# A change to a kernel

A Trainium2 kernel in raw Bass. Each change is traced through the code before it is run; then its result is given, and at the end why.

## The kernel

This version passes the check below. Parts that the changes do not touch are left out, as marked.

~~~python
import numpy as np
from contextlib import ExitStack
import concourse.bass as bass
from concourse import mybir
from concourse.alu_op_type import AluOpType as ALU
F32 = mybir.dt.float32
F16 = mybir.dt.float16
BF16 = mybir.dt.bfloat16
I32 = mybir.dt.int32
ACT = mybir.ActivationFunctionType
AX_X = mybir.AxisListType.X
P = 128
LANE_BITS = 7
# ... lines 14 to 19 left out
ROW_BITS = 13
COL_BITS = 13
# ... lines 22 to 26 left out
    def __init__(self, eng, sem, base=0):
        self.eng, self.sem, self.base, self.n = eng, sem, base, 0
    def step(self, ins):
        ins.then_inc(self.sem, 1)
        self.n += 1
        return self.base + self.n
    def wait(self, value=None):
        self.eng.wait_ge(self.sem, self.base + self.n if value is None else value)
    def enter(self, r, per_round):
        self.before, self.per_round = self.base + self.n, per_round
        self.base, self.n = self.before + r * per_round, 0
    def leave(self, rounds):
        assert self.n == self.per_round, (self.n, self.per_round)
        self.base, self.n = self.before + rounds * self.per_round, 0
class Semaphores:
    def __init__(self, nc):
        self.nc, self.held = nc, []
    def new(self, name):
        self.held.append(self.nc.alloc_semaphore(name))
        return self.held[-1]
# ... lines 47 to 51 left out
SLOTS = 1 << (SLOT_BITS - LANE_BITS)
# ... lines 53 to 71 left out
    whole = buf[:, :]
# ... lines 73 to 75 left out
    runs = runs_of([b for b in src_lay if b not in (a, d, held)], src_lay, dst_lay)
    s_at, d_at = (src_lay[held] * value, dst_lay[held] * value) if fixed else (0, 0)
    sa, da = src_lay[a], dst_lay[a]
    turn, up, down, first, second = [], [], [], 0, da
# ... lines 80 to 82 left out
        first, second = da, 0
# ... lines 84 to 89 left out
SHORT, LONG = 9, SLOT_BITS - 9
class Sort:
    def __init__(self, nc, sems, q, ctx, tag, edges, key_dram, val_dram, n_nodes, c, psum):
        def sb(name, s, dt=F32):
            return ctx.enter_context(nc.sbuf_tensor(f"{tag}_{name}", s, dt))
        def sem(name):
            return sems.new(f"{tag}_{name}")
        self.rows = max(p for p in range(1, P + 1) if edges % p == 0 and edges // p <= SLOTS)
        self.cols = edges // self.rows
        assert edges // self.rows <= SLOTS
        self.key_dram, self.val_dram, self.n_nodes, self.c = key_dram, val_dram, n_nodes, c
        self.key, self.val = sb("key", [self.rows, self.cols], I32), sb("val", [self.rows, self.cols], I32)
        self.buf = [sb("code", [P, SLOTS]), sb("spare", [P, SLOTS])]
        self.half = sb("half", [P, SLOTS // 2])
        self.psum = psum
        self.q, self.s_load, self.s_x = q, sem("load"), sem("x")
        self.s_over, self.s_back, self.s_turned, self.s_half = sem("over"), sem("back"), sem("turned"), sem("half")
# ... lines 107 to 111 left out
        key, val = self.key[:, :], self.val[:, :]
        q = self.q
        q.eng = v
# ... lines 115 to 128 left out
    def short_levels(self, v, levels, after=None):
# ... lines 130 to 184 left out
    def turn_over(self, pe, n):
        pe.wait_ge(self.s_over, n + 1)
        for at in range(8):
# ... lines 188 to 209 left out
class RunIndex:
    def __init__(self, nc, ctx, tag, J, n_tiles):
        def sb(name, s, dt=F32):
            return ctx.enter_context(nc.sbuf_tensor(f"{tag}_{name}", s, dt))
        T = n_tiles
        self.J, self.T = J, T
        self.col, self.newrun = sb("col", [P, J], I32), sb("newrun", [P, J], BF16)
# ... lines 217 to 307 stand in the diff
        q = self.q
        q.eng = v
# ... lines 310 to 321 stand in the diff
        q.step(v.tensor_copy(x.last_row[:, :], self.rowf[:, J - 1:J]))
        do(v.tensor_scalar(x.newrun[:, 1:J], self.same[:, 1:J], -BIG, None, ALU.mult))
        q.step(v.tensor_copy(x.row0_idx[:, :], x.first_row[:, :]))
        do(v.tensor_scalar(self.same[:, :], self.rowf, x.first_row[:, 0:1], None, ALU.is_equal))
        do(v.tensor_reduce(self.n_first, self.same[:, :], AX_X, ALU.add))
        do(v.scalar_tensor_tensor(out=self.fix, in0=c["part_id"][:, 0:1], scalar=float(J), in1=self.n_first,
# ... lines 328 to 336 stand in the diff
        q.wait()
class Spread:
    def __init__(self, nc, sems, q, ctx, tag, runs, own, own_table):
        def sb(name, s, dt=F32):
            return ctx.enter_context(nc.sbuf_tensor(f"{tag}_{name}", s, dt))
        def sem(name):
            return sems.new(f"{tag}_{name}")
        J = runs.J
        self.runs, self.own, self.own_table, self.J, self.q = runs, own, own_table, J, q
        self.starts = nc.dram_tensor(f"{tag}_starts", [P * J, HEADS], F32, kind="Internal").ap()
        self.seed, self.row0 = sb("seed", [P, J, HEADS]), sb("row0", [P, HEADS])
        self.s_clear, self.s_zero = sem("clear"), sem("starts_zero")
        self.s_set, self.s_row0, self.s_seed = sem("starts_set"), sem("row0"), sem("seed")
# ... lines 350 to 358 left out
        g.indirect_dma_start(self.starts, bass.IndirectOffsetOnAxis(ap=self.runs.start_idx[:, t:t + 1], axis=0),
                             self.own[:, t, :], None, bounds_check=P * self.J - 1, oob_is_err=False)\
            .then_inc(self.s_set, 16)
    def first_rows(self, g):
        g.wait_ge(self.s_clear, 2)
        g.indirect_dma_start(self.row0[:, :], None, self.own_table,
                             bass.IndirectOffsetOnAxis(ap=self.runs.row0_idx[:, 0:1], axis=0),
                             bounds_check=self.runs.T * P - 1, oob_is_err=False).then_inc(self.s_row0, 16)
    def sync(self, sp):
        sp.wait_ge(self.s_zero, 16)
        sp.wait_ge(self.s_set, 16 * self.runs.T)
# ... lines 370 to 372 left out
        q.eng = v
# ... lines 374 to 380 left out
class Attend:
    RING = 3
    def __init__(self, nc, top, q, ctx, tag, runs, own_edge, carry, table, D, unit, dve_heads, picked):
        def sb(name, s, dt=F32):
            return ctx.enter_context(nc.sbuf_tensor(f"{tag}_{name}", s, dt))
        def sem(name):
            return top.new(f"{tag}_{name}")
        J, U, W = runs.J, unit, D + 2 * HEADS
        assert J % U == 0
        self.runs, self.own_edge, self.table, self.D, self.U, self.W, self.J = runs, own_edge, table, D, U, W, J
# ... lines 391 to 397 left out
        self.s_rows = [sem(f"rows{i}") for i in range(self.RING)]
# ... lines 399 to 401 left out
    def gpsimd(self, g):
        U, TW = self.U, self.D + HEADS
# ... lines 404 to 411 left out
    def sync(self, sp):
        U = self.U
# ... lines 414 to 424 left out
        q.eng = v
# ... lines 426 to 429 left out
        U, D, F, W, runs, q = self.U, self.D, self.F, self.W, self.runs, self.q
        rows, z = self.ring[u % self.RING], u % self.RING
        high, prior = self.high[u % 2], self.high[1 - u % 2]
        new = runs.newrun[:, u * U:(u + 1) * U]
# ... lines 434 to 440 left out
        q.step(v.scalar_tensor_tensor(out=self.score[:, :, :], in0=self.score[:, :, :], scalar=SLOPE,
                                      in1=self.score[:, :, :], op0=ALU.mult, op1=ALU.max))
# ... lines 443 to 458 left out
        n, step = self.dve_heads, max(1, 1024 // (self.dve_heads * F))
# ... lines 460 to 499 left out
        def sb(name, s, dt=F32):
            return ctx.enter_context(nc.sbuf_tensor(f"pick_{name}", s, dt))
        def sem(name):
            return ctx.enter_context(nc.semaphore(f"pick_{name}"))
        self.units, self.U, self.D, self.T = runs.J // unit, unit, D, runs.T
        self.q, self.runs, self.rows, self.att_dram, self.c = q, runs, rows, att_dram, c
        last = self.units - 1
# ... lines 507 to 509 left out
        self.counts = [sum(many for w, _, many in self.stretches if w == u) for u in range(self.units)]
        self.n, self.chunks = sum(self.counts), len(self.chunk)
        self.early = (last - 1) * self.PER_UNIT
        self.G, S = -(-self.T // self.SPAN), self.SPAN
# ... lines 514 to 516 left out
        self.lane, self.att, self.first = kept[:, n:n + self.G], kept[:, n + self.G:n + self.G + D], sb("first", [P, 16], F16)
        hot = self.G * self.COLS * P // 2
        self.hot = [spare[:, z * hot:(z + 1) * hot].bitcast(BF16).rearrange("p (g e) -> p g e", g=self.G) for z in range(2)]
        at = 2 * hot + 2 * S * D
        self.prod = spare[:, 2 * hot:at].rearrange("p (k d s) -> p k d s", k=2, s=S)
        self.code = spare[:, 0:n]
        self.whole, self.node, self.group, self.step = [spare[:, hot + i * n:hot + (i + 1) * n] for i in range(4)]
        self.codes = [codes, spare[:, at:at + P].bitcast(F16)]
        self.ps_node = ctx.enter_context(nc.psum_tensor("pick_node", [P, 512], F32))
        self.ps_rows = [ctx.enter_context(nc.psum_tensor(f"pick_rows{i}", [P, 512], F32)) for i in range(self.BANKS)]
        self.s_att, self.s_code, self.s_turned, self.s_codes = sem("att"), sem("code"), sem("turned"), sem("codes")
        self.s_table, self.s_node, self.s_hot = sem("table"), sem("node"), sem("hot")
# ... lines 529 to 532 left out
        q, n, U, T, D, S, G = self.q, self.n, self.U, self.T, self.D, self.SPAN, self.G
        q.eng = v
        def do(ins):
            q.step(ins)
            q.wait()
        col = self.runs.col[:, :].rearrange("p (u k) -> p u k", k=U)
        whole, node = self.whole.bitcast(I32), self.node.bitcast(I32)
        for to, shift, mask in ((whole, LANE_BITS, (1 << (COL_BITS - LANE_BITS)) - 1), (node, 0, P - 1)):
# ... lines 541 to 556 left out
        q.step(v.scalar_tensor_tensor(out=self.tile[:, :], in0=self.group, scalar=-float(S), in1=self.tile[:, :],
                                      op0=ALU.mult, op1=ALU.add))
        q.step(v.scalar_tensor_tensor(out=self.code, in0=self.group, scalar=float(P), in1=self.code,
                                      op0=ALU.mult, op1=ALU.add))
        for codes in self.codes:
# ... lines 562 to 564 left out
            q.step(v.tensor_scalar(self.lane[:, g:g + 1], self.c["part_id"][:, :], float(g * P), None, ALU.add))
        q.wait()
        v.sem_inc(self.s_code, 1)
        rest = spare[:, 0:G * D * S].rearrange("p (g d s) -> p g d s", g=G, s=S)
# ... lines 569 to 574 left out
        for part in range(3):
# ... lines 576 to 599 left out
        for i, rows in enumerate((self.ROUND, self.n % self.ROUND)):
# ... lines 601 to 609 left out
        G, per = self.G, self.ROUND // self.COLS
# ... lines 611 to 615 left out
        S, G, D = self.SPAN, self.G, self.D
# ... lines 617 to 624 left out
        G, per, first = self.G, self.ROUND // self.COLS, rounds * (self.ROUND // self.COLS)
# ... lines 626 to 634 left out
    def hots(self, v, chunk):
        v.wait_ge(self.s_node, chunk + 1)
        for g in range(self.G):
            v.tensor_scalar(self.hot[chunk % 2][:, g, :], self.ps_node[:, :], self.lane[:, g:g + 1], None, ALU.is_equal)\
                .then_inc(self.s_hot, 1)
    def vector(self, v, att, chunk):
        q, S, D = self.q, self.SPAN, self.D
        q.eng = v
        if chunk + 1 < self.chunks:
            self.hots(v, chunk + 1)
        u, first, many, i = self.chunk[chunk]
        rows = att.ring[u % att.RING]
        if i == 0 and u >= att.RING:
            v.wait_ge(att.s_stored[u % att.RING], 16 * (u // att.RING))
        tiles = self.c["iota16"][:, 0:S].unsqueeze(1).to_broadcast([P, D, S])
# ... lines 650 to 672 left out
    def __init__(self, nc, top, q, ctx, tag, runs, att, acc, c, space, psum=None, stored=()):
        def sb(name, s, dt=F32):
            return ctx.enter_context(nc.sbuf_tensor(f"{tag}_{name}", s, dt))
        def sem(name):
            return top.new(f"{tag}_{name}")
# ... lines 678 to 722 left out
        def do(ins):
            q.step(ins)
            q.wait()
# ... lines 726 to 790 left out
        def sb(name, s, dt=F32):
            return ctx.enter_context(nc.sbuf_tensor(f"{tag}_{name}", s, dt))
        def sem(name):
            return sems.new(f"{tag}_{name}")
# ... lines 795 to 883 left out
    def __init__(self, nc, sems, q, ctx, c, x_dram, w_dram, own_dram, far_dram, own, table, own_table):
        sb, sem = self.tiles(nc, ctx, sems, "np1", q, c, x_dram, w_dram, own_dram, far_dram, own.shape[1])
        def ps(name):
            return ctx.enter_context(nc.psum_tensor(f"np1_{name}", [P, 512], F32))
        self.own, self.table, self.own_table = own, table, own_table
        self.xnT, self.rows = sb("xnT", [P, 2, self.K, P]), sb("rows", [P, 2, BATCH, self.D + HEADS])
        self.psT, self.psH = [ps(f"psT{i}") for i in range(2)], [ps(f"psH{i}") for i in range(2)]
        self.s_tab, self.s_own = [sem("tab0"), sem("tab1")], sem("own_tab")
# ... lines 892 to 945 left out
    def __init__(self, nc, sems, q, ctx, c, col, x_dram, x_mid, w_dram, own_dram, far_dram, xnT, rows, table, own_table):
        sb, sem = self.tiles(nc, ctx, sems, "mid", q, c, x_dram, w_dram, own_dram, far_dram, col.runs.T)
        def ps(name):
            return ctx.enter_context(nc.psum_tensor(f"mid_{name}", [P, 512], F32))
        self.col, self.acc, self.x_mid = col, col.acc, x_mid
        self.xnT, self.rows, self.table, self.own_table = xnT, rows, table, own_table
        self.recip = sb("recip", [P, self.T, HEADS])
        self.psT, self.psH = [ps(f"psT{i}") for i in range(2)], [ps(f"psH{i}") for i in range(2)]
        self.s_added, self.s_mid, self.s_tab = sem("added"), sem("stored"), sem("table")
# ... lines 955 to 1033 left out
class Experts:
# ... lines 1035 to 1041 left out
        def sb(name, s, dt=F32):
            return ctx.enter_context(nc.sbuf_tensor(f"ffn_{name}", s, dt))
        def sem(name):
            return ctx.enter_context(nc.semaphore(f"ffn_{name}"))
# ... lines 1046 to 1127 left out
    def vector(self, v, r, e):
        E, BT = self.E, self.BT
# ... lines 1130 to 1139 left out
class Mix:
    R = 3
    def __init__(self, nc, ctx, gates, ffn, x, space, x_dram, out_dram):
        E, rows, DIM = ffn.products.shape
        self.T, self.E, self.DIM, self.N = rows // P, E, DIM, out_dram.shape[0]
        self.gate, self.products, self.x_dram, self.out_dram, self.x = gates.gate, ffn.products, x_dram, out_dram, x
        def sem(name):
            return ctx.enter_context(nc.semaphore(f"mix_{name}"))
        B, size = BATCH, BATCH * E * DIM
        self.batches, self.per = self.T // B, E * B
        assert self.T % B == 0
        self.ring = [space[:, z * size:(z + 1) * size].rearrange("p (t e d) -> p t e d", t=B, e=E) for z in range(self.R)]
        self.s_in, self.s_v, self.s_out = sem("in"), sem("v"), sem("out")
        self.s_ring = [sem(f"ring{z}") for z in range(self.R)]
# ... lines 1154 to 1192 left out
def divide(q, v, whole, rest, quotient, spare, d):
    def do(ins):
        q.step(ins)
        q.wait()
    do(v.tensor_scalar(rest, whole, 1.0 / d, None, ALU.mult))
    do(v.tensor_copy(spare, rest))
    do(v.tensor_copy(quotient, spare))
    for op, step in ((ALU.is_lt, -1.0), (ALU.is_ge, 1.0)):
        do(v.scalar_tensor_tensor(out=rest, in0=quotient, scalar=-float(d), in1=whole, op0=ALU.mult, op1=ALU.add))
        do(v.tensor_scalar(rest, rest, 0.0 if step < 0 else float(d), step, op, ALU.mult))
        do(v.tensor_tensor(quotient, quotient, rest, ALU.add))
    do(v.scalar_tensor_tensor(out=rest, in0=quotient, scalar=-float(d), in1=whole, op0=ALU.mult, op1=ALU.add))
LIVE = P - 1
SHORT_ROUNDS, TURNING = 1, 4
GROUPS = 3
WIDE = 33
CHAINS = GROUPS * WIDE
UNIT_STEPS = 30
class ChainIndex:
    def __init__(self, nc, ctx, tag, edges, n_tiles, kept):
        def sb(name, s, dt=F32):
            return ctx.enter_context(nc.sbuf_tensor(f"{tag}_{name}", s, dt))
        self.steps = -(-edges // (LIVE * CHAINS))
        self.M, self.T, self.chunks = self.steps * LIVE, n_tiles, self.steps * CHAINS
        self.slots = self.M * CHAINS
        self.rows = P * self.chunks
        M, T = self.M, n_tiles
        self.col, self.end_lane = sb("col", [P, self.chunks], I32), sb("end_lane", [P, self.chunks], F16)
        self.newrun, self.endrun = sb("newrun", [WIDE, GROUPS, M], BF16), sb("endrun", [WIDE, GROUPS, M], BF16)
# ... lines 1222 to 1228 stand in the diff
        assert x.slots <= P * SLOTS and x.chunks % 2 == 0 and x.chunks // 2 <= 512
        self.index, self.q, self.c, self.flat, self.att = index, q, c, flat, att
# ... lines 1231 to 1233 left out
        slot, spare = att.ring[2][:, :, :].rearrange("p u w -> p (u w)"), att.hot[:, :, :, :].rearrange("p b u l -> p (b u l)")
# ... lines 1235 to 1237 left out
        self.code = ends.bitcast(I32).rearrange("p (g m) -> p g m", g=GROUPS)[:, :, 0:M]
        self.end = ends.rearrange("p (g k l) -> p g k l", g=GROUPS, l=P)
# ... lines 1240 to 1246 stand in the diff
        self.row0 = ctx.enter_context(nc.sbuf_tensor(f"{tag}_row0", [WIDE, GROUPS, HEADS], F32))
# ... lines 1248 to 1254 stand in the diff
        self.s_seed, self.s_filled, self.s_units = sem("seed"), sem("filled"), sem("units")
    def load(self, sp):
# ... lines 1257 to 1263 stand in the diff
    def fill(self, sp):
        x = self.index
# ... lines 1266 to 1275 left out
    def places(self, g):
        g.iota(self.place.rearrange("p (k l) -> p k l", k=self.index.steps), [[0, self.index.steps], [1, LIVE]], base=0,
               channel_multiplier=0, allow_small_or_imprecise_dtypes=True).then_inc(self.s_place, 1)
        g.wait_ge(self.s_col, 1)
    def set_starts(self, g):
# ... lines 1281 to 1285 left out
                .then_inc(self.s_set, 16)
        for n in range(GROUPS):
# ... lines 1288 to 1296 stand in the diff
            q.step(ins)
            q.wait()
        def backwards(ap):
            return bass.AP(ap.tensor, ap.offset + M - 1, [list(ap.ap[0]), [-1, M]])
        q.step(v.memset(x.fix_idx[:, :], NOWHERE))
        q.step(v.memset(x.first_row[:, :], -2.0))
# ... lines 1303 to 1327 stand in the diff
        do(v.tensor_copy(rowf, rowf.bitcast(I32)))
        q.step(v.memset(new[:, :, 0:1], 1.0))
# ... lines 1330 to 1354 left out
        whole, rest, quotient, step = [t[0:CHAINS, 0:1] for t in self.div]
        do(v.tensor_reduce(whole, chain, AX_X, ALU.add))
        do(v.tensor_scalar(whole, whole, 1.0, None, ALU.subtract))
        divide(q, v, whole, rest, quotient, self.div_i[0:CHAINS, 0:1], LIVE)
        do(v.scalar_tensor_tensor(out=step, in0=rest, scalar=float(x.chunks), in1=c["part_id"][0:CHAINS, :],
# ... lines 1360 to 1372 stand in the diff
            q.step(v.tensor_copy(x.end_lane[:, i * half:(i + 1) * half], ps[1][:, i, 0:half]))
        q.wait()
# ... lines 1375 to 1388 left out
    def turn_index(self, pe, which, rows):
        x, ident = self.index, self.c["ident"]
        half = x.chunks // 2
        for k in range(x.steps):
            for g in range(GROUPS):
                at = (k * GROUPS + g) * WIDE
                last = pe.transpose(self.att.psS[which][0:rows.shape[3], at // half, at % half:at % half + WIDE], rows[:, g, k, :],
# ... lines 1396 to 1410 stand in the diff
    SUB, NSUB = 11, 3
    def __init__(self, nc, top, q, ctx, tag, index, carry, table, D, c):
        def sb(name, s, dt=F32):
            return ctx.enter_context(nc.sbuf_tensor(f"{tag}_{name}", s, dt))
        def sem(name):
            return top.new(f"{tag}_{name}")
# ... lines 1417 to 1436 left out
        self.s_rows = [sem(f"rows{z}") for z in range(GROUPS)]
        self.s_stored = [sem(f"stored{z}") for z in range(GROUPS)]
        self.s_tail = [sem(f"tail{z}") for z in range(GROUPS)]
        self.s_own = [sem(f"own{z}") for z in range(GROUPS)]
        self.s_idx, self.s_e, self.s_taken, self.s_drop = sem("idx"), sem("e"), sem("taken"), sem("drop")
        self.s_exp, self.s_back, self.s_iota, self.s_msg = sem("exp"), sem("back"), sem("iota"), sem("msg")
        self.s_sum, self.s_out, self.s_carry = sem("sum"), sem("out"), sem("carry_in")
        self.s_pad_pe, self.s_pad_pool = sem("pad_pe"), sem("pad_pool")
    def gather(self, g, n, z):
        g.wait_ge(self.s_stored[z], n(16, 16))
        g.sem_inc(self.s_pad_pool, 1)
        g.tensor_copy(self.idx[:, z, :], self.index.col[:, bass.ds(n(CHAINS, z * WIDE), WIDE)]).then_inc(self.s_idx, 1)
# ... lines 1449 to 1515 left out
    def weigh(self, a, n, z):
        TW, W = self.TW, self.W
# ... lines 1518 to 1604 left out
    def sb(name, s, dt=F32):
        return ctx.enter_context(nc.sbuf_tensor(f"const_{name}", s, dt))
# ... lines 1607 to 1626 left out
class Gates:
    def __init__(self, nc, ctx, acc, self_rows, own, s_acc, bias_dram, gamma_dram, beta_dram, E, parts, space):
        T, W = acc.shape[1], HEADS * E
        def sb(name, s, dt=F32):
            return ctx.enter_context(nc.sbuf_tensor(f"gate_{name}", s, dt))
        def sem(name):
            return ctx.enter_context(nc.semaphore(f"gate_{name}"))
# ... lines 1634 to 1672 left out
    def vector(self, v, part):
# ... lines 1674 to 1680 left out
        def do(ins):
            q.step(ins)
            q.wait()
# ... lines 1684 to 1740 left out
        v.wait_ge(self.s_exp, part + 1)
# ... lines 1742 to 1746 left out
def gnn_moe_kernel(nc, x_dram, src, dst, W, a_l, a_r, W_gat, att_src, att_dst, b_gat, ln_gamma, ln_beta, W1, b1, W2,
# ... lines 1748 to 1752 left out
    E1, E2 = src.shape[0], edge_index.shape[1]
    J2 = SLOTS
    table1 = nc.dram_tensor("table1", [T * P, TW1], F32, kind="Internal").ap()
    table2 = nc.dram_tensor("table2", [T * P, TW2], F32, kind="Internal").ap()
    own_table1 = nc.dram_tensor("own_table1", [T * P, HEADS], F32, kind="Internal").ap()
    own_table2 = nc.dram_tensor("own_table2", [T * P, HEADS], F32, kind="Internal").ap()
    with ExitStack() as ctx:
        def sb(name, s, dt=F32, where=ctx):
            return where.enter_context(nc.sbuf_tensor(name, s, dt))
        c = make_constants(nc, ctx)
        q = Steps(None, ctx.enter_context(nc.semaphore("vector_steps")))
        sems = Semaphores(nc)
        own = sb("own", [P, T, HEADS])
        runs = RunIndex(nc, ctx, "e2", J2, T)
        kept = [sb("e1_end_idx", [P, T], I32), sb("e1_fix_idx", [P, 1], I32), sb("e1_first_row", [P, 1]), sb("e1_last_row", [P, 1])]
        carry1 = sb("at1_carry", [P, TW1 + HEADS])
        early = ctx.enter_context(ExitStack())
# ... lines 1770 to 1780 stand in the diff
            with nc.Block() as block:
                @block.sync
                def _(sp):
                    order.sync(sp)
                    np1.load(sp)
                    sp.wait_ge(s_far, 1)
                    for a in range(4):
                        sp.dma_start(starts1.rearrange("(a p j) h -> a p (j h)", a=4, p=P)[a], order2.buf[0][:, 0:800])\
                            .then_inc(s_low, 16)
                    np1.store(sp)
                    sp.wait_ge(s_low, 64)
                    sp.wait_ge(order.s_over, 1 + LONG)
                    sp.dma_start(flat.rearrange("(p j) -> p j", p=P), order.out[:, :]).then_inc(s_flat, 16)
                    sp.wait_ge(s_flat, 16)
# ... lines 1795 to 1800 stand in the diff
                        g = k - SHORT + np1.batches - 1
                        if g >= 0:
# ... lines 1803 to 1814 left out
                def _(pe):
                    np1.tensor(pe)
# ... lines 1817 to 1827 stand in the diff
                def _(sp):
                    found.load(sp)
# ... lines 1830 to 1843 left out
                def _(pe):
# ... lines 1845 to 1849 left out
                    with pe.Fori(0, TURNING) as r:
# ... lines 1851 to 1856 left out
                        att.turn_scores(pe, n, 1)
                        att.add_runs(pe, n, 1)
# ... lines 1859 to 1877 stand in the diff
                    for z in range(GROUPS):
                        att.weigh(a, n0, z)
                        att.take_sums(a, n0, z)
                    with a.Fori(0, TURNING) as r:
# ... lines 1882 to 1887 left out
                        att.weigh(a, n, 1)
                        att.take_sums(a, n, 1)
# ... lines 1890 to 1895 stand in the diff
                            att.weigh(a, n, z)
                            att.take_sums(a, n, z)
                @block.vector
                def _(v):
# ... lines 1900 to 1904 left out
                    v.wait_ge(found.s_units, 16 * GROUPS)
# ... lines 1906 to 1910 left out
                    for r in range(TURNING):
# ... lines 1912 to 1923 left out
                        att.weigh_rows(v, n, 2)
# ... lines 1925 to 1931 stand in the diff
                        for z in range(GROUPS):
# ... lines 1933 to 1942 stand in the diff
        sems.clear()
        x1 = nc.dram_tensor("x_mid", [T * P, DIM], F32, kind="Internal").ap()
        with ExitStack() as second:
# ... lines 1946 to 1948 left out
            spread = Spread(nc, sems, q, second, "at2", runs, rows2[:, :, TW2:TW2 + HEADS], own_table2)
            with ExitStack() as stage:
                acc1 = sb("acc1", [P, T, TW1 + HEADS], where=stage)
                col = Collect(nc, sems, q, stage, "co1", chains, att, acc1, c, xnT[:, 0, :])
                mid = Middle(nc, sems, q, stage, c, col, x_dram, x1, W_gat, att_dst, att_src, xnT, rows2, table2, own_table2)
                with nc.Block() as block:
# ... lines 1955 to 1960 left out
                    def _(g):
                        col.fix(g)
                        behind = 4
                        for b in range(mid.batches + behind):
# ... lines 1965 to 1967 left out
                            if b >= behind:
                                g.wait_ge(mid.s_rows, b - behind + 1)
# ... lines 1970 to 2094 left out
~~~

## The check

Each version is built for the chip and then run in the instruction-level simulator with its race detector on. The run must end, and the outputs must be finite and agree with the reference within bounds. A version can fail by a data race, a semaphore race, a deadlock, NaN or inf, wrong values, a read of memory that it has not written, or a refusal by the build. The simulator fills memory that was never written with NaN and refuses most reads of bytes that still belong to an earlier tile.

## Change 1, to the kernel above

~~~diff
--- before.py
+++ after.py
@@ -217,91 +217,119 @@
         self.end_idx, self.start_idx = sb("end_idx", [P, T], I32), sb("start_idx", [P, T], I32)
         self.fix_idx, self.row0_idx = sb("fix_idx", [P, 1], I32), sb("row0_idx", [P, 1], I32)
         self.first_row, self.last_row = sb("first_row", [P, 1]), sb("last_row", [P, 1])
-class CountTiles:
+class RankTiles:
     def __init__(self, nc, ctx, n_tiles, psum):
         def sb(name, s, dt=F32):
-            return ctx.enter_context(nc.sbuf_tensor(f"count_{name}", s, dt))
+            return ctx.enter_context(nc.sbuf_tensor(f"rank_{name}", s, dt))
         T = n_tiles
         self.T, self.psum = T, psum
-        self.lane16, self.tile16 = sb("lane16", [P, SLOTS], F16), sb("tile16", [P, SLOTS], F16)
-        self.hot, self.hot_t = sb("hot", [P, 4, P, Counts.GROUP], F16), sb("hot_t", [P, 4, T, Counts.GROUP], F16)
-        self.count, self.none, self.first, self.last = sb("n", [P, T]), sb("none", [P, T]), sb("first", [P, T]), sb("last", [P, T])
-        self.before_t, self.zero_t = sb("before_t", [P, T]), sb("zero_t", [P, T])
-class Counts:
-    GROUP = 8
-    def __init__(self, sems, q, tag, tiles, J, c):
+        self.past, self.parts = sb("past", [P, T, P], BF16), sb("parts", [P, 2, SLOTS], BF16)
+        self.less, self.one = sb("less", [P, 2, SLOTS // 2], BF16), sb("one", [P, 1], BF16)
+        self.node, self.first_row, self.lane = sb("node", [P, T]), sb("first_row", [P, T]), sb("lane", [P, 1])
+        self.row, self.row_i = sb("row", [P, 1]), sb("row_i", [P, 1], I32)
+        self.n, self.many = sb("n", [P, T, 2]), sb("many", [P, T])
+        self.first, self.last = sb("first", [P, T + 1]), sb("last", [P, T])
+        self.count, self.none, self.before_t = sb("count", [P, T]), sb("none", [P, T]), sb("before_t", [P, T])
+        self.shift, self.corner = sb("shift", [P, P]), sb("corner", [P, P])
+    def constants(self, g, ones, s_const):
+        g.affine_select(out=self.shift[:, :], in_=ones, pattern=[[1, P]], compare_op=ALU.is_equal, fill=0.0, base=1,
+                        channel_multiplier=-1).then_inc(s_const, 1)
+        g.memset(self.corner[:, :], 0.0).then_inc(s_const, 1)
+        g.wait_ge(s_const, 2)
+        g.memset(self.corner[0:1, P - 1:P], 1.0).then_inc(s_const, 1)
+class Ranks:
+    def __init__(self, sems, q, tag, tiles, J, edges, c, iota):
         def sem(name):
             return sems.new(f"{tag}_{name}")
-        self.t, self.q, self.J, self.c = tiles, q, J, c
-        self.ps_count, self.ps_pre = tiles.psum[:, 0:tiles.T], tiles.psum[:, 512:512 + 2 * tiles.T]
-        self.s_codes, self.s_hot, self.s_used = sem("codes"), sem("hot"), sem("hot_used")
-        self.s_count, self.s_pre, self.s_cnt_sb = sem("count"), sem("pre"), sem("cnt_sb")
-    def lanes(self, v, code, itmp):
+        self.t, self.q, self.J, self.H, self.edges, self.c, self.iota = tiles, q, J, J // 2, edges, c, iota
+        self.ps = [tiles.psum[:, i * 512:i * 512 + J // 2] for i in range(2)]
+        self.ps_many, self.ps_next = tiles.psum[:, 0:tiles.T], tiles.psum[:, 512:512 + tiles.T]
+        self.s_parts, self.s_rows, self.s_used = sem("rank_parts"), sem("rank_rows"), sem("rank_used")
+        self.s_many, self.s_first, self.s_next = sem("rank_many"), sem("rank_first"), sem("rank_next")
+    def past(self, v, code):
+        q, t, T, c = self.q, self.t, self.t.T, self.c
+        q.eng = v
+        tile = c["iota16"][:, 0:T]
+        q.step(v.memset(t.one[:, :], 1.0))
+        q.step(v.memset(t.first[:, T:T + 1], float(self.edges)))
+        q.step(v.tensor_scalar(t.lane[:, :], c["part_id"][:, :], float(1 << COL_BITS), None, ALU.mult))
+        q.step(v.tensor_scalar(t.row_i[:, :], code[:, 0:1], ((1 << ROW_BITS) - 1) << COL_BITS, None, ALU.bitwise_and))
+        q.wait()
+        q.step(v.tensor_scalar(t.node[:, :], tile, float(1 << (COL_BITS + LANE_BITS)), t.lane[:, 0:1], ALU.mult, ALU.add))
+        q.step(v.tensor_scalar(t.row[:, :], t.row_i[:, :], 1.0 / (1 << COL_BITS), None, ALU.mult))
+        q.wait()
+        q.step(v.tensor_scalar(t.first_row[:, :], tile, -float(P), t.row[:, 0:1], ALU.mult, ALU.add))
+        q.wait()
+        q.step(v.tensor_tensor(t.past[:, :, :], self.iota.unsqueeze(1).to_broadcast([P, T, P]),
+                               t.first_row[:, :].unsqueeze(2).to_broadcast([P, T, P]), ALU.is_gt))
+    def differences(self, v, code, prior, one, two):
         q, t, J = self.q, self.t, self.J
         q.eng = v
-        def do(ins):
-            q.step(ins)
+        bits = ROW_BITS - LANE_BITS
+        for part, mask in enumerate((((1 << bits) - 1) << (COL_BITS + LANE_BITS), (P - 1) << COL_BITS)):
+            q.step(v.tensor_scalar(one, code, mask, None, ALU.bitwise_and))
+            q.step(v.tensor_scalar(two, prior, mask, None, ALU.bitwise_and))
             q.wait()
-        q.step(v.memset(t.zero_t[:, :], 0.0))
-        do(v.tensor_scalar(itmp, code, COL_BITS, P - 1, ALU.logical_shift_right, ALU.bitwise_and))
-        do(v.tensor_copy(t.lane16[:, 0:J], itmp))
-        do(v.tensor_scalar(itmp, code, COL_BITS + LANE_BITS, (1 << (ROW_BITS - LANE_BITS)) - 1,
-                           ALU.logical_shift_right, ALU.bitwise_and))
-        do(v.tensor_copy(t.tile16[:, 0:J], itmp))
-        v.sem_inc(self.s_codes, 1)
-    def hots(self, v, r, per_round, i):
-        G, t, c = self.GROUP, self.t, self.c
-        v.wait_ge(self.s_used, r * per_round + (i + 1))
-        at = bass.ds(r * (per_round * G) + i * G, G)
-        v.tensor_tensor(t.hot[:, i % 4, :, :], t.lane16[:, at].unsqueeze(1).to_broadcast([P, P, G]),
-                        c["each16"][:, :, :], ALU.is_equal)
-        v.tensor_tensor(t.hot_t[:, i % 4, :, :], t.tile16[:, at].unsqueeze(1).to_broadcast([P, t.T, G]),
-                        c["each16"][:, 0:t.T, :], ALU.is_equal).then_inc(self.s_hot, 1)
+            q.step(v.tensor_tensor(t.parts[:, part, 0:J], one, two, ALU.subtract))
+            q.wait()
+        v.sem_inc(self.s_parts, 1)
+    def begin_rows(self, pe):
+        pe.sem_inc(self.s_used, 2)
+        pe.wait_ge(self.s_parts, 1)
+    def rows(self, pe, at, first, i):
+        t, H = self.t, self.H
+        past = t.past[:, bass.ds(at + i, 1), :].rearrange("p o q -> p (o q)")
+        for half in range(2):
+            pe.wait_ge(self.s_used, first * 2 + (2 * i + half + 1))
+            pe.matmul(self.ps[half], past, t.parts[:, 0, half * H:(half + 1) * H], start=True, stop=False)
+            pe.matmul(self.ps[half], past, t.parts[:, 1, half * H:(half + 1) * H], start=False, stop=True)\
+                .then_inc(self.s_rows, 1)
+    def below(self, v, at, first, i):
+        t, H = self.t, self.H
+        for half in range(2):
+            v.wait_ge(self.s_rows, first * 2 + (2 * i + half + 1))
+            v.tensor_scalar(t.less[:, half, 0:H], self.ps[half], t.node[:, bass.ds(at + i, 1)], 0.0, ALU.is_lt, ALU.add,
+                            accum_out=t.n[:, bass.ds(at + i, 1), half]).then_inc(self.s_used, 1)
+    def end_rows(self, pe):
+        t, T = self.t, self.t.T
+        pe.wait_ge(self.s_used, 2 * T + 2)
+        for i in range(T):
+            last = pe.matmul(self.ps_many[:, i:i + 1], t.past[:, i, :], t.one[:, :], start=True, stop=True)
+        last.then_inc(self.s_many, 1)
+        pe.wait_ge(self.s_first, 1)
+        pe.matmul(self.ps_next, t.shift[:, :], t.first[:, 0:T], start=True, stop=False)
+        pe.matmul(self.ps_next, t.corner[:, :], t.first[:, 1:T + 1], start=False, stop=True).then_inc(self.s_next, 1)
     def positions(self, v, start_idx):
         t, T, q = self.t, self.t.T, self.q
         q.eng = v
         def do(ins):
             q.step(ins)
             q.wait()
-        v.wait_ge(self.s_count, 1)
-        do(v.tensor_copy(t.count[:, :], self.ps_count))
-        v.sem_inc(self.s_cnt_sb, 1)
-        v.wait_ge(self.s_pre, 1)
-        do(v.tensor_tensor_scan(t.before_t[:, :], t.zero_t[:, :], self.ps_pre[:, T:2 * T], 0.0, ALU.add, ALU.add))
-        do(v.tensor_tensor(t.before_t[:, :], t.before_t[:, :], self.ps_pre[:, T:2 * T], ALU.subtract))
-        do(v.tensor_tensor(t.first[:, :], t.before_t[:, :], self.ps_pre[:, 0:T], ALU.add))
+        v.wait_ge(self.s_used, 2 * T + 2)
+        do(v.tensor_tensor(t.many[:, :], t.n[:, :, 0], t.n[:, :, 1], ALU.add))
+        v.wait_ge(self.s_many, 1)
+        do(v.tensor_scalar(t.before_t[:, :], self.ps_many, 1.0, float(self.J), ALU.subtract, ALU.mult))
+        do(v.tensor_tensor(t.many[:, :], t.many[:, :], t.before_t[:, :], ALU.add))
+        do(v.tensor_scalar(t.first[:, 0:T], t.many[:, :], 0.0, None, ALU.max))
+        v.sem_inc(self.s_first, 1)
+        v.wait_ge(self.s_next, 1)
+        do(v.tensor_tensor(t.count[:, :], self.ps_next, t.first[:, 0:T], ALU.subtract))
         do(v.tensor_scalar(t.none[:, :], t.count[:, :], 0.0, float(NOWHERE), ALU.is_equal, ALU.mult))
-        do(v.tensor_tensor(t.before_t[:, :], t.first[:, :], t.none[:, :], ALU.add))
+        q.step(v.tensor_scalar(t.last[:, :], self.ps_next, 1.0, 0.0, ALU.subtract, ALU.max))
+        do(v.tensor_tensor(t.before_t[:, :], t.first[:, 0:T], t.none[:, :], ALU.add))
         do(v.tensor_copy(start_idx, t.before_t[:, :]))
-    def last_positions(self, v):
-        t, q = self.t, self.q
-        q.step(v.tensor_tensor(t.last[:, :], t.first[:, :], t.count[:, :], ALU.add))
-        q.wait()
-        q.step(v.tensor_scalar(t.last[:, :], t.last[:, :], 1.0, 0.0, ALU.subtract, ALU.max))
-        q.wait()
-    def begin_counts(self, pe):
-        pe.sem_inc(self.s_used, 4)
-        pe.wait_ge(self.s_codes, 1)
-        pe.matmul(self.ps_count, self.c["ones"][:, :], self.t.zero_t[:, :], start=True, stop=False)
-    def counts(self, pe, r, per_round, i):
-        pe.wait_ge(self.s_hot, r * per_round + (i + 1))
-        for k in range(self.GROUP):
-            last = pe.matmul(self.ps_count, self.t.hot[:, i % 4, :, k], self.t.hot_t[:, i % 4, :, k], start=False, stop=False)
-        last.then_inc(self.s_used, 1)
-    def end_counts(self, pe):
-        t, T, c = self.t, self.t.T, self.c
-        pe.matmul(self.ps_count, c["ones"][:, :], t.zero_t[:, :], start=False, stop=True).then_inc(self.s_count, 1)
-        pe.wait_ge(self.s_cnt_sb, 1)
-        pe.matmul(self.ps_pre[:, 0:T], c["before"][:, :], t.count[:, :], start=True, stop=True)
-        pe.matmul(self.ps_pre[:, T:2 * T], c["ones"][:, :], t.count[:, :], start=True, stop=True)\
-            .then_inc(self.s_pre, 1)
 class Runs:
-    def __init__(self, sems, q, tag, index, order, tiles, c):
+    def __init__(self, sems, q, tag, index, order, tiles, c, iota):
         assert index.J == SLOTS and order.rows == P and order.cols == SLOTS
         self.index, self.J, self.q, self.c, self.code = index, index.J, q, c, order.out
         self.itmp, self.rowf, self.same = order.key, order.val[:, :].bitcast(F32), order.buf[1]
         self.fix, self.n_first = tiles.before_t[:, 0:1], tiles.before_t[:, 1:2]
-        self.counts = Counts(sems, q, tag, tiles, index.J, c)
+        self.prior, self.s_prior = order.val[:, :], sems.new(f"{tag}_prior")
+        self.s_sorted, self.sorted = order.s_over, 1 + LONG
+        self.ranks = Ranks(sems, q, tag, tiles, index.J, order.rows * order.cols, c, iota)
+    def load_prior(self, a):
+        a.wait_ge(self.s_sorted, self.sorted)
+        a.dma_start(self.prior[1:P, :].bitcast(F32), self.code[0:P - 1, :]).then_inc(self.s_prior, 16)
     def read(self, v):
         J, c, x = self.J, self.c, self.index
         code = self.code[:, :].bitcast(I32)
@@ -310,12 +338,15 @@
         def do(ins):
             q.step(ins)
             q.wait()
-        self.counts.lanes(v, code, self.itmp[:, :])
+        q.step(v.memset(self.prior[0:1, :], 0))
+        self.ranks.past(v, code)
+        q.step(v.tensor_scalar(x.col[:, :], code, (1 << COL_BITS) - 1, None, ALU.bitwise_and))
+        v.wait_ge(self.s_prior, 16)
+        q.wait()
+        self.ranks.differences(v, code, self.prior, self.itmp[:, :], self.same[:, :].bitcast(I32))
         do(v.tensor_scalar(self.itmp[:, :], code, COL_BITS, (1 << ROW_BITS) - 1,
                            ALU.logical_shift_right, ALU.bitwise_and))
-        q.step(v.tensor_copy(self.rowf, self.itmp[:, :]))
-        q.step(v.tensor_scalar(x.col[:, :], code, (1 << COL_BITS) - 1, None, ALU.bitwise_and))
-        q.wait()
+        do(v.tensor_copy(self.rowf, self.itmp[:, :]))
         do(v.tensor_tensor(self.same[:, 1:J], self.rowf[:, 1:J], self.rowf[:, 0:J - 1], ALU.not_equal))
         q.step(v.memset(x.newrun[:, 0:1], -BIG))
         q.step(v.tensor_copy(x.first_row[:, :], self.rowf[:, 0:1]))
@@ -328,9 +359,8 @@
                                   op0=ALU.mult, op1=ALU.add))
         do(v.tensor_scalar(x.fix_idx[:, :], self.fix, 1.0, None, ALU.subtract))
     def positions(self, v):
-        x, t, q = self.index, self.counts.t, self.q
-        self.counts.positions(v, x.start_idx[:, :])
-        self.counts.last_positions(v)
+        x, t, q = self.index, self.ranks.t, self.q
+        self.ranks.positions(v, x.start_idx[:, :])
         q.step(v.tensor_tensor(t.last[:, :], t.last[:, :], t.none[:, :], ALU.add))
         q.wait()
         q.step(v.tensor_copy(x.end_idx[:, :], t.last[:, :]))
@@ -1222,7 +1252,7 @@
         self.start_idx, self.row0_idx = sb("start_idx", [P, T], I32), sb("row0_idx", [WIDE, GROUPS], I32)
         self.end_idx, self.fix_idx, self.first_row, self.last_row = kept
 class ChainRuns:
-    def __init__(self, nc, sems, q, ctx, tag, index, flat, tiles, att, own, own_table, starts, c):
+    def __init__(self, nc, sems, q, ctx, tag, index, edges, flat, tiles, att, own, own_table, starts, c):
         def sem(name):
             return sems.new(f"{tag}_{name}")
         x, M, K = index, index.M, index.steps
@@ -1240,7 +1270,7 @@
         at += GROUPS * K * P
         self.place, self.by_chain = slot[0:WIDE, at:at + M], slot[0:CHAINS, at + M:at + 2 * M]
         self.tmp = slot[0:WIDE, at + 2 * M:at + 2 * M + GROUPS * K].rearrange("p (g k) -> p g k", g=GROUPS)
-        self.even, self.itmp = spare[:, 0:self.J].bitcast(I32), spare[:, self.J:2 * self.J].bitcast(I32)
+        self.even, self.prior, self.itmp, self.itmp2 = [spare[:, i * self.J:(i + 1) * self.J].bitcast(I32) for i in range(4)]
         self.rowf = spare[0:WIDE, 0:GROUPS * M].rearrange("p (g m) -> p g m", g=GROUPS)
         homes = [slot[0:WIDE, 0:M * HEADS], slot[0:WIDE, M * HEADS:2 * M * HEADS], spare[0:WIDE, 0:M * HEADS]]
         self.seeds = [home.rearrange("p (m h) -> p m h", h=HEADS) for home in homes]
@@ -1248,7 +1278,7 @@
         self.div = [ctx.enter_context(nc.sbuf_tensor(f"{tag}_div{i}", [P, x.T], F32)) for i in range(4)]
         self.div_i = ctx.enter_context(nc.sbuf_tensor(f"{tag}_div_i", [P, x.T], I32))
         self.units = nc.dram_tensor(f"{tag}_own_units", [K, GROUPS, WIDE, LIVE * HEADS], F32, kind="Internal").ap()
-        self.counts = Counts(sems, q, tag, tiles, self.J, c)
+        self.ranks = Ranks(sems, q, tag, tiles, self.J, edges, c, att.iota)
         self.s_code, self.s_even, self.s_chain, self.s_place = sem("code_in"), sem("even_in"), sem("by_chain_in"), sem("place")
         self.s_colf, self.s_turn, self.s_col, self.s_starts = sem("colf"), sem("index_turned"), sem("col"), sem("starts_found")
         self.s_ends, self.s_index, self.s_set, self.s_row0 = sem("ends"), sem("index"), sem("starts_set"), sem("row0")
@@ -1257,7 +1287,9 @@
         x = self.index
         sp.dma_start(self.code, self.flat[0:x.slots].bitcast(I32).rearrange("(g i m) -> i g m", g=GROUPS, i=WIDE))\
             .then_inc(self.s_code, 16)
-        sp.dma_start(self.even, self.flat[0:P * self.J].bitcast(I32).rearrange("(p j) -> p j", p=P)).then_inc(self.s_even, 16)
+        codes = self.flat[0:P * self.J].bitcast(I32).rearrange("(p j) -> p j", p=P)
+        sp.dma_start(self.even, codes).then_inc(self.s_even, 16)
+        sp.dma_start(self.prior[1:P, :], codes[0:P - 1, :]).then_inc(self.s_even, 16)
         sp.dma_start(self.by_chain, self.flat[0:x.slots].rearrange("(p m) -> p m", p=CHAINS)).then_inc(self.s_chain, 16)
     def by_group(self, g):
         return self.starts[g * WIDE * self.index.M:(g + 1) * WIDE * self.index.M, :].rearrange("(i m) h -> i m h", i=WIDE)
@@ -1288,9 +1320,8 @@
             g.indirect_dma_start(self.row0[:, n, :], None, self.own_table,
                                  bass.IndirectOffsetOnAxis(ap=x.row0_idx[:, n:n + 1], axis=0),
                                  bounds_check=x.T * P - 1, oob_is_err=False).then_inc(self.s_row0, 16)
-    COUNT_ROUNDS = 5
     def vector(self, v):
-        x, q, c, counts = self.index, self.q, self.c, self.counts
+        x, q, c, ranks = self.index, self.q, self.c, self.ranks
         M, K = x.M, x.steps
         q.eng = v
         def do(ins):
@@ -1303,25 +1334,26 @@
         q.step(v.memset(x.last_row[:, :], -1.0))
         q.step(v.memset(x.col[96:P, :], 0))
         q.step(v.memset(self.row0[:, :, :], 0.0))
+        q.step(v.memset(self.prior[0:1, :], 0))
         v.wait_ge(self.s_code, 16)
         do(v.tensor_scalar(self.colf.bitcast(I32), self.code, (1 << COL_BITS) - 1, None, ALU.bitwise_and))
         do(v.tensor_copy(self.colf, self.colf.bitcast(I32)))
         v.sem_inc(self.s_colf, 1)
         do(v.tensor_scalar(x.row0_idx[:, :], self.code[:, :, 0], COL_BITS, (1 << ROW_BITS) - 1,
                            ALU.logical_shift_right, ALU.bitwise_and))
-        v.wait_ge(self.s_even, 16)
-        counts.lanes(v, self.even, self.itmp)
+        v.wait_ge(self.s_even, 32)
+        v.wait_ge(self.att.s_iota, 1)
+        ranks.past(v, self.even)
         v.wait_ge(self.s_turn, 1)
         half, ps = x.chunks // 2, self.att.psS
         for i in range(2):
             q.step(v.tensor_copy(x.col[0:LIVE, i * half:(i + 1) * half], ps[0][0:LIVE, i, 0:half]))
         q.wait()
         v.sem_inc(self.s_col, 1)
-        per_round = self.J // counts.GROUP // self.COUNT_ROUNDS
-        with v.Fori(0, self.COUNT_ROUNDS) as r:
-            for i in range(per_round):
-                counts.hots(v, r, per_round, i)
-        counts.positions(v, x.start_idx[:, :])
+        ranks.differences(v, self.even, self.prior, self.itmp, self.itmp2)
+        for t in range(x.T):
+            ranks.below(v, 0, 0, t)
+        ranks.positions(v, x.start_idx[:, :])
         v.sem_inc(self.s_starts, 1)
         rowf, new = self.rowf, self.colf
         do(v.tensor_scalar(rowf.bitcast(I32), self.code, COL_BITS, (1 << ROW_BITS) - 1, ALU.logical_shift_right, ALU.bitwise_and))
@@ -1360,13 +1392,12 @@
                                   op0=ALU.mult, op1=ALU.add))
         do(v.scalar_tensor_tensor(out=step, in0=quotient, scalar=float(CHAINS), in1=step, op0=ALU.mult, op1=ALU.add))
         do(v.tensor_copy(x.fix_idx[0:CHAINS, :], step))
-        counts.last_positions(v)
         whole, quotient, step, lane = [t[:, :] for t in self.div]
-        divide(q, v, counts.t.last[:, :], whole, quotient, self.div_i[:, :], M)
+        divide(q, v, ranks.t.last[:, :], whole, quotient, self.div_i[:, :], M)
         divide(q, v, whole, lane, step, self.div_i[:, :], LIVE)
         do(v.scalar_tensor_tensor(out=step, in0=step, scalar=float(CHAINS), in1=quotient, op0=ALU.mult, op1=ALU.add))
         do(v.scalar_tensor_tensor(out=step, in0=lane, scalar=float(x.chunks), in1=step, op0=ALU.mult, op1=ALU.add))
-        do(v.tensor_tensor(step, step, counts.t.none[:, :], ALU.add))
+        do(v.tensor_tensor(step, step, ranks.t.none[:, :], ALU.add))
         q.step(v.tensor_copy(x.end_idx[:, :], step))
         v.wait_ge(self.s_turn, 2)
         for i in range(2):
@@ -1396,15 +1427,13 @@
                                     ident[0:WIDE, 0:WIDE])
         last.then_inc(self.s_turn, 1)
     def tensor(self, pe):
-        counts = self.counts
+        ranks = self.ranks
         pe.wait_ge(self.s_colf, 1)
         self.turn_index(pe, 0, self.colf.rearrange("p g (k l) -> p g k l", k=self.index.steps))
-        counts.begin_counts(pe)
-        per_round = self.J // counts.GROUP // self.COUNT_ROUNDS
-        with pe.Fori(0, self.COUNT_ROUNDS) as r:
-            for i in range(per_round):
-                counts.counts(pe, r, per_round, i)
-        counts.end_counts(pe)
+        ranks.begin_rows(pe)
+        for t in range(self.index.T):
+            ranks.rows(pe, 0, 0, t)
+        ranks.end_rows(pe)
         pe.wait_ge(self.s_ends, 1)
         self.turn_index(pe, 1, self.end)
 class ChainAttend:
@@ -1770,11 +1799,10 @@
         turned = early.enter_context(nc.psum_tensor("turned", [P, SLOTS], F32))
         chains = ChainIndex(nc, early, "e1", E1, T, kept)
         order2 = Sort(nc, sems, q, early, "e2", E2, edge_index[1], edge_index[0], N, c, turned)
-        tiles = CountTiles(nc, early, T, turned)
-        found2 = Runs(sems, q, "e2", runs, order2, tiles, c)
+        tiles = RankTiles(nc, early, T, turned)
         flat = nc.dram_tensor("e1_flat", [P * SLOTS], F32, kind="Internal").ap()
         starts1 = nc.dram_tensor("e1_starts", [P * 800, HEADS], F32, kind="Internal").ap()
-        s_flat, s_far, s_low = sems.new("flat"), sems.new("far_low"), sems.new("starts_low")
+        s_flat, s_far, s_low, s_const = sems.new("flat"), sems.new("far_low"), sems.new("starts_low"), sems.new("matrices")
         with ExitStack() as stage:
             order = Sort(nc, sems, q, stage, "e1", E1, src, dst, N, c, turned)
             np1 = First(nc, sems, q, stage, c, x_dram, W, a_l, a_r, own, table1, own_table1)
@@ -1795,6 +1823,7 @@
                 @block.gpsimd
                 def _(g):
                     g.memset(order2.buf[0][:, :], -BIG).then_inc(s_far, 1)
+                    tiles.constants(g, c["ones"][:, :], s_const)
                 @block.vector
                 def _(v):
                     def after(k):
@@ -1817,11 +1846,12 @@
                     order.tensor(pe)
         with ExitStack() as stage:
             att = ChainAttend(nc, sems, q, stage, "at1", chains, carry1, table1, D1, c)
-            found = ChainRuns(nc, sems, q, stage, "e1", chains, flat, tiles, att, own, own_table1, starts1, c)
+            found2 = Runs(sems, q, "e2", runs, order2, tiles, c, att.iota)
+            found = ChainRuns(nc, sems, q, stage, "e1", chains, E1, flat, tiles, att, own, own_table1, starts1, c)
             rest = chains.steps - SHORT_ROUNDS - TURNING
-            ahead, per_round = 8, 40
-            shares = [range(0, 7), range(7, 14), range(14, 20), range(20, 27), range(27, 33), range(33, per_round)]
-            assert 2 * TURNING == LONG and (ahead + per_round * rest) * Counts.GROUP == J2
+            ahead, per_round = 1, 16
+            shares = [range(0, 3), range(3, 6), range(6, 9), range(9, 11), range(11, 14), range(14, per_round)]
+            assert 2 * TURNING == LONG and ahead + per_round * rest == T
             n0 = counter(0, 0)
             with nc.Block() as block:
                 @block.sync
@@ -1859,19 +1889,19 @@
                         order2.turn_back(pe, r * 2 + 1)
                         att.turn_scores(pe, n, 2)
                         att.add_runs(pe, n, 2)
-                    found2.counts.begin_counts(pe)
+                    found2.ranks.begin_rows(pe)
                     for i in range(ahead):
-                        found2.counts.counts(pe, 0, 0, i)
+                        found2.ranks.rows(pe, 0, 0, i)
                     with pe.Fori(0, rest) as r:
                         n = counter(r, SHORT_ROUNDS + TURNING)
                         for z in range(GROUPS):
                             att.turn_scores(pe, n, z)
                             for i in shares[2 * z]:
-                                found2.counts.counts(pe, r, per_round, ahead + i)
+                                found2.ranks.rows(pe, r * per_round + ahead, r * per_round + ahead, i)
                             att.add_runs(pe, n, z)
                             for i in shares[2 * z + 1]:
-                                found2.counts.counts(pe, r, per_round, ahead + i)
-                    found2.counts.end_counts(pe)
+                                found2.ranks.rows(pe, r * per_round + ahead, r * per_round + ahead, i)
+                    found2.ranks.end_rows(pe)
                 @block.scalar
                 def _(a):
                     att.begin_scalar(a)
@@ -1890,6 +1920,7 @@
                         order2.copy_back(a, r * 2 + 1)
                         att.weigh(a, n, 2)
                         att.take_sums(a, n, 2)
+                    found2.load_prior(a)
                     with a.Fori(0, rest) as r:
                         n = counter(r, SHORT_ROUNDS + TURNING)
                         for z in range(GROUPS):
@@ -1925,7 +1956,7 @@
                         order2.low_stages(v, k + 1)
                     found2.read(v)
                     for i in range(ahead):
-                        found2.counts.hots(v, 0, 0, i)
+                        found2.ranks.below(v, 0, 0, i)
                     with v.Fori(0, rest) as r:
                         n = counter(r, SHORT_ROUNDS + TURNING)
                         q.enter(r, GROUPS * UNIT_STEPS)
@@ -1933,10 +1964,10 @@
                             att.one_hots(v, n, z)
                             att.scores(v, n, z)
                             for i in shares[2 * z]:
-                                found2.counts.hots(v, r, per_round, ahead + i)
+                                found2.ranks.below(v, r * per_round + ahead, r * per_round + ahead, i)
                             att.weigh_rows(v, n, z)
                             for i in shares[2 * z + 1]:
-                                found2.counts.hots(v, r, per_round, ahead + i)
+                                found2.ranks.below(v, r * per_round + ahead, r * per_round + ahead, i)
                         q.leave(rest)
                     found2.positions(v)
         early.close()
~~~

### Trace

1. Diff, in order.
- `CountTiles`/`Counts` become `RankTiles`/`Ranks`: new SBUF `past`, `parts`, `less`, `one`, `node`, `n`, `first` (T+1 wide), `shift`, `corner`; PSUM `turned` banks 0 and 1; semaphores `rank_parts`, `rank_rows`, `rank_used`, `rank_many`, `rank_first`, `rank_next`.
- `Runs`: `prior` aliases `order.val`; new semaphore `s_prior`; `load_prior` is a DMA.
- `ChainRuns`: `prior` and `itmp2` in `spare`; a second DMA on `s_even`; loops over T.
- Main: `tiles.constants` on GpSimd, `s_const`; `found2` built after `att`; `ahead, per_round = 1, 16`; new shares; `load_prior` on ScalarE.

2. Sizes. The old assert with 2*TURNING = LONG = 8 gives SLOT_BITS 17, so SLOTS = 1024 and `turned` is 4096 B, exactly two banks. The old `(8 + 40*rest)*8 == 1024` gives rest = 3, so steps = 8, M = 1016, chunks = 792. The new assert needs T = 1 + 48 = 49. For `found2` J = 1024 and H = 512: each `self.ps[i]` is one full bank, within the 512-column limit. T is otherwise defined in left-out lines.

3. Is the algorithm right? `past[p, q]` for tile t is `iota > row[p] - 128t`, so it is 1 when row[p] < 128t + q. The codes are sorted, so the ones form a prefix of partitions 0..p*. The matmul sums `code[p] - code[p-1]` over that prefix and telescopes to the masked `code[p*, j]`, given `prior[0:1] = 0`. `below` counts j with value < `node` = t*2^20 + q*2^13. Then first = (many-1)*J + n. With many = 0 the sum is 0: node > 0 gives n = J and first 0; node 0 gives -J, clipped to 0. Correct.

4. Does BF16 lose bits? The tile part is at most 63 times 2^20 and the lane difference at most 127 times 2^13: six and seven significant bits. Both fit BF16, and the fp32 sum has 13 significant bits. The masks are applied on I32 before the subtraction, and the VectorE fp32 path holds these exactly. Precision closes.

5. `shift`: predicate 1 - p + j == 0 keeps p = j+1, so out[m] = first[m+1]. `corner[0,127]` = 1 gives out[127, t] = first[0, t+1]. Column T is memset to `edges`. So `ps_next` is the next node's first position; count and last (next-1, floored at 0) follow. Padding codes of the e1 sort are made in left-out lines; with rows past every node they fall outside the counts.

6. Handshake for found2. `begin_rows` adds 2 to `s_used`. Tile 0: half 0 waits used ≥ 1, half 1 waits ≥ 2; both pass. VectorE waits rows ≥ 1 and 2. Tile 1 (r=0, i=0, first=1): half 0 waits ≥ 3, so one `below` done, which is tile 0's half 0. Middle, r=1, i=5, tile 22: waits 45 and 46, meaning 43 and 44 reads done; the 43rd is tile 21's half 0 (2*21+1). Last, r=2, i=15, tile 48: waits 97 and 98. `end_rows` waits 2*49+2 = 100 = 2 + 98. Each bank is read out before its next write, so no bank conflict. `less` half h is rewritten only after that chain as well.

7. Is `ps_many` in bank 0 safe? PE starts it after used 100, so every VectorE read is complete. Each column is a lone start=True group; clearing the written bits leaves data in place, as the Trainium skill's PSUM page says. `ps_next` is the only open group in bank 1, and VectorE reads it after `s_next`.

8. Deadlock in the interleave? VectorE now consumes what PE produces, opposite to before. PE order: `turn_scores(z)`, rows, `add_runs(z)`, rows. VectorE order: `scores`, below, `weigh_rows`, below. The two sequences align share for share; `turn_scores` would need to wait on `weigh_rows(z)` to cycle. Its body is left out; its placement as the turn of the scores gives no such edge. Shares cover 0..15 on both sides.

9. Whether `load_prior` can be stuck or early: it waits `s_over >= 9`. In the first stage the sync queue waits the same 1+LONG before storing `order.out`, so 9 marks the sorted output. ScalarE has issued all its turning work by then, and for the ninth increment VectorE needs nothing later from it. VectorE waits `s_prior` 16 before `differences`. `rowf` overwrites the same `val` bytes only after `differences` has waited its reads out. The row 0 memset is disjoint from partitions 1..127. `same` is `buf[1]`; the DMA has read `code` before `s_prior`, and `code` is never written here.

10. For `ChainRuns`, two DMAs add to `s_even`, and the wait is for the full 32, so no partial count can pass. `prior` rows 1..127 come from flat rows 0..126; row 0 is memset. J stands in a left-out line; the old five-round loop and the 800-wide starts fit J = 800, so four views need 3200 words. `seeds[2]` already takes M*HEADS words of `spare`; HEADS is not printed, but at 4 that is 4064. The slice fits on those numbers.

11. Reuse of tiles from found to found2. `past` is last read by PE before `s_many`, `first` before `s_next`; VectorE waits both in the first `positions`. `last` and `none` are consumed in found's vector code before `found2.read`. `fix` and `n_first` in `before_t` are finished before `found2.positions`. Closed.

12. Producer visibility inside `past`: `node` and `row` follow a `q.wait` on `lane` and `row_i`; `first_row` is waited before `past`. PE reads `past` and `parts` after `s_parts`, which follows a full `q.wait`. `n` is read in `positions` after the accumulating instructions' own increments.

13. `constants`: `corner` is memset, then GpSimd waits 2 before rewriting one element, as the Trainium skill's GPSIMD page requires across cores. Nobody waits for count 3; PE reads `corner` in the next block, so the boundary of `nc.Block()` carries the order. No printed line contradicts that.

14. New reads by name: `c["iota16"][:, 0:T]` needs 49 columns, `att.iota` must be an access pattern of 128 columns, and `v.wait_ge(self.att.s_iota, 1)` now precedes `s_col`. GpSimd waits `s_col` at the end of `places`; if the `s_iota` increment came after that wait, there would be a cycle. Those lines are left out and no verdict rests on them.

15. Operands: `tensor_scalar` reads PSUM, takes an SBUF [P,1] scalar, writes BF16 to SBUF and accumulates into F32 `n`. GpSimd never touches PSUM. Space: past 12544 B + parts 4096 + less 2048 + matrices 1024 against 8192 + 3136 + 4096 removed, a growth near 5 KiB with the total not formable.

16. Weighing: arithmetic, counts, bank reuse and aliasing all close. The riskiest new access is the DMA into `order.val`, closed by `a.wait_ge(self.s_sorted, self.sorted)` and `v.wait_ge(self.s_prior, 16)`. Residual risk sits in unseen definitions of `iota` and the space total. The forecast is a pass.

Verdict before the run: it passes the check (chance of passing: 72 in 100).

### Result

The version passed the check. It also gave the right result on a Trainium2 chip.

## Why change 1 passed

A near version failed with a data race:

~~~text
RaceCondition: Single-core race (core 0)
WRITE(rank_less) without proper synchronization with prior op WRITE(rank_less) which is DVE instruction #467, but this WRITE is only synchronized with DVE instructions through #466.
[cut]
~~~

From that version to this one:

~~~diff
--- before.py
+++ after.py
@@ -225,5 +225,5 @@
         self.T, self.psum = T, psum
         self.past, self.parts = sb("past", [P, T, P], BF16), sb("parts", [P, 2, SLOTS], BF16)
-        self.less, self.one = sb("less", [P, SLOTS // 2], BF16), sb("one", [P, 1], BF16)
+        self.less, self.one = sb("less", [P, 2, SLOTS // 2], BF16), sb("one", [P, 1], BF16)
         self.node, self.first_row, self.lane = sb("node", [P, T]), sb("first_row", [P, T]), sb("lane", [P, 1])
         self.row, self.row_i = sb("row", [P, 1]), sb("row_i", [P, 1], I32)
@@ -289,5 +289,5 @@
         for half in range(2):
             v.wait_ge(self.s_rows, first * 2 + (2 * i + half + 1))
-            v.tensor_scalar(t.less[:, 0:H], self.ps[half], t.node[:, bass.ds(at + i, 1)], 0.0, ALU.is_lt, ALU.add,
+            v.tensor_scalar(t.less[:, half, 0:H], self.ps[half], t.node[:, bass.ds(at + i, 1)], 0.0, ALU.is_lt, ALU.add,
                             accum_out=t.n[:, bass.ds(at + i, 1), half]).then_inc(self.s_used, 1)
     def end_rows(self, pe):
~~~

The fragile place is the dump output of `below`. No printed line reads `t.less`, but every `v.tensor_scalar` there writes it with no `q.wait()` in between. The order must come through TensorE.

In `rows`, half h of tile i waits `first * 2 + (2 * i + half + 1)` on `s_used`, which starts at 2. So the `s_rows` increment that VectorE awaits proves that all its half-steps are done except the immediately preceding one. For tile 1 half 0 the wait is 3: tile 0 half 0 is done, while tile 0 half 1 may still run.

With `t.less[:, half, 0:H]`, consecutive writes hit different halves, and the same half returns two steps later, exactly what that chain covers. The two PSUM banks follow the same distance.

The near version wrote `t.less[:, 0:H]` every time, one step apart. Its message, WRITE(rank_less) against #467 but ordered only through #466, is that one-step shortfall. The ids are not printed beside code, so the pairing with two adjacent `below` writes is likely.

The deciding rule, that VectorE writes to the same bytes need proper synchronization between them, here a completed wait, comes from the message. The skill calls VectorE strict FIFO, but also says its DRAIN is not a visibility fence. It does not settle this write-after-write. The near version on a chip: not run.

The trace in hindsight. The forecast was right. Step 6 decided it: its counts (waits 45 and 46 at tile 22, 97 and 98 at tile 48, 100 at the end) recount correctly. Its clause "`less` half h is rewritten only after that chain as well" closes the real hazard, though briefly, and step 16 ranked the `order.val` DMA as riskier.

Step 13 is false in "as the Trainium skill's GPSIMD page requires across cores": both `corner` memsets start at partition 0, so the same core serves partition 0 in each, and that page's case is a read of another core's partitions.

Step 8 (body of `turn_scores`), step 9's "VectorE needs nothing later from it", step 10 (J = 800, HEADS = 4), and step 14 rested on left-out lines. The pass settles that the deadlock, the `iota` shapes and the space doubt cause no failure here.

To carry over. When a loop reuses a buffer and relies on another engine's handshake for order, count how many steps back that handshake proves complete, and compare it with the reuse distance of every output, including dump outputs that nothing reads.
